# Graph network layers with sorted edges, attention, segment sums and layer norm

A Trainium2 kernel in raw Bass, and a series of changes to it. Each change is traced through the code, then its result is given.

The kernel sorts edge lists with a sorting network on DVE, whose wide strides go through PE transposes into pi, and uses the sorted indices to gather edge rows. While sorting runs, a dense stream normalises the node rows in 49 blocks on three lanes: PE, ACT and DVE each take a part in its steps, PE and DVE from the one list `order`, a few at a time between sort turns. The edge layers then run in 7 blocks of 896 columns on two lanes, with PE matmuls into PSUM, ACT functions, and DVE scans that form the segment sums in T1 and T2. Pool gathers and scatters rows, and SP issues most of the other loads and stores. Counted semaphores such as pe_n, act_n and dve_n order the engines, and `link` makes DVE wait for its own last instruction.

## The inputs

The reference program's inputs, by name, type and shape:

~~~text
x: float32 [100000, 32]
src: int32 [25000]
dst: int32 [25000]
edge_attr_16: float32 [25000, 16]
edge_attr_32: float32 [25000, 32]
edge_weight: float32 [25000]
L0_gnn_W1: float32 [48, 64]
L0_gnn_b1: float32 [64]
L0_gnn_W2: float32 [64, 32]
L0_gnn_b2: float32 [32]
L1_gnn_w: float32 [4, 32, 32]
L1_gnn_fc_w: float32 [1, 64]
L1_gnn_fc_b: float32 [1]
L1_gnn_bias: float32 [32]
L2_gnn_weight: float32 [32, 32]
L3_gnn_eps: float32 [5]
L3_gnn_W1: float32 [5, 32, 32]
L3_gnn_b1: float32 [5, 32]
L3_gnn_W2: float32 [5, 32, 32]
L3_gnn_b2: float32 [5, 32]
~~~

## The kernel

This version passes the check below. Parts that the changes do not touch are left out, as marked.

~~~python
from contextlib import ExitStack
import concourse.bass as bass
from concourse import mybir
F32 = mybir.dt.float32
I32 = mybir.dt.int32
U8 = mybir.dt.uint8
I8 = mybir.dt.int8
ALU = mybir.AluOpType
ACT = mybir.ActivationFunctionType
AXX = mybir.AxisListType.X
P = 128
NODES, EDGES, F = 100000, 25000, 32
C = P // F
NT = -(-EDGES // (C * P))
J = NT * P
ROWS = C * J
KB = 7
NB = NT // KB
W = KB * P
HALF = 32768
SC = HALF // P
EP, ER = 125, 200
ATT = 16 + 32 + 1 + 1
ROW4 = 2 * F
NEG = -1.0e30
EPS = 1e-5
SPLIT, PAD, FAR = 51000.0, 110000.0, 30000.0
HID = 64
GINE = 1
NL = 3 + GINE
DJ = NODES // C
DW = 512
DR = DW // P
ND = -(-DJ // DW)
DL = 3
BG = 14
NW = 9 * C + 5
N_CONST = 12
assert NT % KB == 0 and ROWS % (P * BG) == 0
STEPS = {
    "turn_in": (1, 1, 0, 0, 0), "rows_in": (1, 1, 0, 1, 0), "rows_out": (1, 1, 0, 0, 1), "ln": (2, 3, 1, 0, 0),
    "mlp": (2, 1, 1, 0, 0), "edge": (4, 4, 1, 0, 0), "score": (1, 1, 1, 0, 0), "attend": (8, 0, 5, 0, 0),
    "scale": (1, 1, 1, 0, 0), "to_row4": (2, 2, 1, 0, 0), "from_row4": (2, 4, 0, 0, 0), "final": (1, 3, 2, 0, 0),
}
D_PE, D_ACT, D_DVE = 8, 15, 5
def dense_order():
    order = []
    for k in range(D_PE * (-(-ND // DL)) + 6):
        for lane in range(DL):
            u, n = divmod(k - 3 * lane, D_PE)
            if u >= 0 and DL * u + lane < ND:
                order.append((DL * u + lane, n))
    return order
FILL = (3, 20, 6)
class Count:
    def __init__(self, pe=0, act=0, dve=0, load=0, store=0):
        self.pe, self.act, self.dve, self.load, self.store = pe, act, dve, load, store
def count_steps():
    before, now = {}, [(0,) * 5, (0,) * 5]
    def step(lane, kind, *key):
        assert key not in before
        before[key] = Count(*now[lane])
        now[lane] = tuple(a + b for a, b in zip(now[lane], STEPS[kind]))
    for b in range(NB):
        step(b % 2, "turn_in", "turn", 1, b)
    for L in range(3):
        if L == 1:
# ... lines 68 to 74 left out
        if L == 0:
            for b in range(NB):
                step(b % 2, "turn_in", "turn", 0, b)
        before["back", L] = Count(*now[1])
        for b in range(NB):
# ... lines 80 to 94 left out
def build(nc, x, src, dst, ea16, ea32, ew, w1a, b1a, w2a, b2a, watt, fcw, fcb, batt, wz, wzt, eps, wg, bg, out):
    ctx = ExitStack()
    with ctx:
        def sb(name, shape, dt=F32):
            return ctx.enter_context(nc.sbuf_tensor(name, shape, dt))
        def sem(name):
            return ctx.enter_context(nc.semaphore(name))
        def dram(name, shape, dt=F32):
            return nc.dram_tensor(name, shape, dt, kind="Internal").ap()
# ... lines 104 to 114 left out
        EA = rest[:, :]
        at = [0]
        def part(n):
            a = rest[:, at[0]:at[0] + n]
            at[0] += n
            assert at[0] <= J
            return a
# ... lines 122 to 129 left out
        NS, NE, PF, QB = (sb(n, [P, J], U8) for n in ("not_start", "not_end", "first_seg", "last_seg"))
        RI = [sb(f"rows{i}", [P, W]) for i in range(2)]
        AB = [sb(f"arg{i}", [P, W]) for i in range(2)]
        HB = [sb(f"hid{i}", [P, W]) for i in range(2)]
        X3 = [sb(f"res{i}", [P, W]) for i in range(2)]
        RA = sb("edge_rows", [P, KB * C * ATT])
        mask8 = RA[:, 0:98].bitcast(U8).rearrange("p (m f) -> p m f", m=2)
        G = [RA[:, i * BG * F:(i + 1) * BG * F] for i in range(2)]
# ... lines 138 to 170 left out
        ps = [[ctx.enter_context(nc.psum_tensor(f"ps{l}{u}", [P, 1024], F32)) for u in range(2)] for l in range(2)]
# ... lines 172 to 197 left out
        gx = [sem("x_src_rows"), sem("x_dst_rows")]
        pe_n = [sem("pe_lane0"), sem("pe_lane1")]
        act_n = [sem("act_lane0"), sem("act_lane1")]
        dve_n = [sem("dve_lane0"), sem("dve_lane1")]
# ... lines 202 to 209 left out
        cr_rdy, cr_mm, cr_used = sem("carry_ready"), sem("carry_shifted"), sem("carry_used")
        gs = [sem(f"picked_in{i}") for i in range(C * NT // BG)]
        ss = [sem(f"put_out{i}") for i in range(C * NT // BG)]
        upd_n = sem("updates_out")
        zeroed = sem("zeroed")
# ... lines 215 to 217 left out
        fin = sem("final_put")
        block = ctx.enter_context(nc.Block())
        def blk(t, b):
            return t[:, b * W:(b + 1) * W]
        def rows128(t, b):
            return t.rearrange("(b k p c) w -> b p k (c w)", b=NB, k=KB, p=P, c=C)[b]
        def xrows(t, i):
            j0 = min(i * DW, DJ - DW)
            return t.rearrange("(j c) f -> j (c f)", c=C)[j0:j0 + DW, :].rearrange("(p r) q -> p (r q)", r=DR)
        NA = KB * C * ATT
        att_buf = [T1[:, i * NA:(i + 1) * NA] for i in range(2)]
        N4 = KB * C * ROW4
        r4_buf = [T1[:, i * N4:(i + 1) * N4] for i in range(2)]
        g4_buf = [T2[:, i * N4:(i + 1) * N4] for i in range(2)]
        before, _ = count_steps()
        order = dense_order()
        def kview(t):
            return t.rearrange("p (k w) -> p k w", k=KB)
        def dense_blocks(l):
            return -(-(ND - l) // DL)
        def uses(b):
            return b // 2
        @block.sync
        def _(sp):
            sp.wait_ge(consts, N_CONST)
            sp.wait_ge(w_zero, 1)
            n = 0
            def win(o, i):
                nonlocal n
                sp.dma_start(o, i).then_inc(w_in, 16)
                n += 1
            def column(v):
                return v.rearrange("(f o) -> f o", o=1)
            with nc.allow_non_contiguous_dma(reason="small weights"):
                for c in range(C):
                    q = slice(F * c, F * c + F)
                    g, h = divmod(c, 2)
                    win(wA[q, g, HID * h:HID * h + HID], w1a[0:F, :])
                    win(wE[16 * c:16 * c + 16, g, HID * h:HID * h + HID], w1a[F:F + 16, :])
                    win(wB[HID * h:HID * h + HID, g, q], w2a)
                    win(wat[q, :], watt.rearrange("f h o -> f (h o)"))
                    win(wZ[q, 0, q], wzt)
                    win(wG[q, :, q], wg[:, 8:10, :])
                    win(bg_c[q, :], bg[:, 8:10])
                    win(b2a_c[q, :], column(b2a))
                    win(batt_c[q, :], column(batt))
                for h in range(2):
                    win(b1a_c[HID * h:HID * h + HID, :], column(b1a))
                win(fcr[:, :], fcw.to_broadcast([P, 2 * F]))
                win(fcb_c, fcb.rearrange("(o w) -> o w", o=1).to_broadcast([P, 1]))
                win(eps_g, eps.rearrange("(o w) -> o w", o=1)[:, 4:5].to_broadcast([P, GINE]))
            assert n == NW
            sp.dma_start(nat_src, src.rearrange("(p r) -> p r", r=ER)).then_inc(src_in, 16)
            sp.dma_start(nat_dst, dst.rearrange("(p r) -> p r", r=ER)).then_inc(nat_in, 16)
            sp.dma_start(nat_w, ew.rearrange("(p r) -> p r", r=ER)).then_inc(nat_in, 16)
            sp.dma_start(nat16, ea16.rearrange("(p r) w -> p (r w)", r=ER)).then_inc(nat_in, 16)
            sp.dma_start(nat32, ea32.rearrange("(p r) w -> p (r w)", r=ER)).then_inc(nat_in, 16)
            sp.wait_ge(nat_rows, 4)
            sp.dma_start(attN.rearrange("(p r) w -> p (r w)", r=ER), nat_att).then_inc(attn_out, 16)
            for b in range(NB):
                sp.dma_start(upd.rearrange("(b p r) w -> b p (r w)", b=NB, p=P)[b], RI[0][:, :]).then_inc(zeroed, 16)
# ... lines 279 to 293 left out
            def masks_out(i):
                sp.wait_ge(mask_rdy, i + 1)
                with nc.allow_non_contiguous_dma(reason="rows of 196 bytes"):
                    sp.dma_start(mask_d[i].rearrange("m (p f) -> p m f", p=P), mask8).then_inc(mask_out, 16)
                sp.wait_ge(mask_out, 16 * (i + 1))
            def masks_in(i):
                for m, o in ((0, NS), (1, NE)):
                    for c in range(C):
                        sp.dma_start(o[F * c:F * c + F, :],
                                     mask_d[i][m:m + 1, c * J:(c + 1) * J].to_broadcast([F, J])).then_inc(mask_in, 16)
            def after_list(i, k):
                sp.wait_ge(srt_rdy, k)
                sp.dma_start(list_d.rearrange("(p f) o -> p (f o)", p=P), t0[:, 0:256]).then_inc(srt_out, 16)
                sp.wait_ge(srt_out, 16 * k)
                sp.dma_start(t1[0:98, 0:256].rearrange("q (g p) -> q g p", g=2),
                             list_d.rearrange("n o -> (n o)")[0:ROWS].rearrange("(g q p) -> q g p", g=2, q=98)).then_inc(nb_in, 16)
# ... lines 310 to 320 left out
            def lane_done(l, n):
                if n.pe:
                    sp.wait_ge(pe_n[l], n.pe)
                if n.act:
                    sp.wait_ge(act_n[l], n.act)
                if n.store:
                    sp.wait_ge(st_n[l], 16 * n.store)
            def load(l, n, ap):
                lane_done(l, n)
                sp.dma_start(kview(RI[l][:, :]) if len(ap.shape) == 3 else RI[l][:, :], ap).then_inc(ld_n[l], 16)
            def store(l, n, ap):
                sp.wait_ge(act_n[l], n.act + 1)
                sp.dma_start(ap, kview(RI[l][:, :]) if len(ap.shape) == 3 else RI[l][:, :]).then_inc(st_n[l], 16)
            def edge_rows(b, free):
                free(b)
                sp.dma_start(kview(RA[:, :]), rows128(attS, b)).then_inc(ra_in, 16)
            for L in range(3):
                def read_before(b):
                    if b:
                        sp.wait_ge(act_n[(b - 1) % 2], before["msg", L, b - 1].act + 1)
# ... lines 341 to 351 left out
            def read4(b):
                if b:
                    sp.wait_ge(dve_n[(b - 1) % 2], before["to4", b - 1].dve + 1)
                else:
                    sp.wait_ge(act_n[(NB - 1) % 2], before["msg", 2, NB - 1].act + 1)
# ... lines 357 to 363 left out
        def _(pool):
            done = [0]
            def const(i):
                done[0] += 1
                i.then_inc(consts, 1)
                pool.wait_ge(consts, done[0])
            def bands(t, c, value):
                q = slice(F * c, F * c + F)
                const(nc.gpsimd.memset(t[q, q], value))
# ... lines 373 to 388 left out
            def gather(o, t, index, m, signal):
                nc.gpsimd.indirect_dma_start(
                    out=o, out_offset=None, in_=t, in_offset=bass.IndirectOffsetOnAxis(ap=index[:, m:m + 1], axis=0),
                    bounds_check=t.shape[0] - 1, oob_is_err=False).then_inc(signal, 16)
            def scatter(t, index, m, i, signal):
                nc.gpsimd.indirect_dma_start(
                    out=t, out_offset=bass.IndirectOffsetOnAxis(ap=index[:, m:m + 1], axis=0), in_=i, in_offset=None,
                    bounds_check=t.shape[0] - 1, oob_is_err=False).then_inc(signal, 16)
            def tiles(b):
                return [(k * C + c, c * NT + b * KB + k) for k in range(KB) for c in range(C)]
# ... lines 399 to 414 left out
            def updates(L):
# ... lines 416 to 421 left out
                for i in range(nb + 1):
                    if i < nb:
                        with pool.If(first[i] < ROWS):
                            if i >= 2:
                                pool.wait_ge(ss[i - 2], 16 * BG * (L + 1))
                            for m in range(BG):
                                gather(G[i % 2][:, m * F:(m + 1) * F], table, frm, i * BG + m, gs[i])
                    if i >= 1:
                        with pool.If(first[i - 1] < ROWS):
                            pool.wait_ge(gs[i - 1], 16 * BG * (L + 1))
                            for m in range(BG):
                                scatter(upd, home, (i - 1) * BG + m, G[(i - 1) % 2][:, m * F:(m + 1) * F], ss[i - 1])
                for i in range(nb):
                    with pool.If(first[i] < ROWS):
                        pool.wait_ge(ss[i], 16 * BG * (L + 1))
                pool.sem_inc(upd_n, 1)
            for L in range(3):
                updates(L)
# ... lines 440 to 456 left out
        def _(act):
            def one(i, l):
                i.then_inc(act_n[l], 1)
            def wait_pe(l, v):
                act.wait_ge(pe_n[l], v)
            def copy(l, o, i):
                one(nc.scalar.activation(o, i, ACT.Copy), l)
            def act_rows_in(l, n, o):
                wait_pe(l, n.pe + 1)
                copy(l, o, ps[l][0][:, 0:W])
            def act_rows_out(l, n, free=None):
                wait_pe(l, n.pe + 1)
                if n.store:
                    act.wait_ge(st_n[l], 16 * n.store)
                copy(l, RI[l][:, :], ps[l][1][:, 0:W])
            def act_ln(l, n, shift):
                wait_pe(l, n.pe + 1)
                one(nc.scalar.activation(HB[l][:, :], ps[l][0][:, 0:W], ACT.Square, bias=shift), l)
                wait_pe(l, n.pe + 2)
                one(nc.scalar.activation(HB[l][:, :], ps[l][1][:, 0:W], ACT.Ln, bias=eps_c), l)
                act.wait_ge(act_n[l], n.act + 2)
                one(nc.scalar.activation(HB[l][:, :], HB[l][:, :], ACT.Exp, scale=-0.5), l)
            def act_relu(l, v, o, u, bias):
                wait_pe(l, v)
                one(nc.scalar.activation(o, ps[l][u][:, 0:W], ACT.Relu, bias=bias), l)
            act.wait_ge(nat_in, 16 * 4)
            rows = nat_att.rearrange("p (r w) -> p r w", w=ATT)
            nc.scalar.activation(rows[:, :, 0:16], nat16.rearrange("p (r w) -> p r w", w=16), ACT.Copy).then_inc(nat_rows, 1)
            nc.scalar.activation(rows[:, :, 16:48], nat32.rearrange("p (r w) -> p r w", w=32), ACT.Copy).then_inc(nat_rows, 1)
            nc.scalar.activation(rows[:, :, 48], nat_w, ACT.Copy).then_inc(nat_rows, 1)
            nc.scalar.activation(rows[:, :, 49], nat_dst, ACT.Copy).then_inc(nat_rows, 1)
            act.wait_ge(nat_rows, 4)
            for i in range(DL):
                act.dma_start(dR[i], xrows(x, i)).then_inc(dld[i], 16)
            act.wait_ge(ready, 2)
            def dense_store(i):
                l, u = i % DL, i // DL
                act.wait_ge(ddve[l], D_DVE * (u + 1))
                if i == ND - 1:
                    act.wait_ge(dst_[(i - 1) % DL], 16 * ((i - 1) // DL + 1))
                act.dma_start(xrows(out, i), dX[l]).then_inc(dst_[l], 16)
            def dense(i, n):
                l, u = i % DL, i // DL
                A, H, q = dA[l], dH[l], dP[l]
                pe0, act0, dve0 = D_PE * u, D_ACT * u, D_DVE * u
                def go(o, i_, f, **k):
                    nc.scalar.activation(o, i_, f, **k).then_inc(dact[l], 1)
                def power():
                    go(H, q[0], ACT.Ln, bias=eps_c)
                    act.wait_ge(dact[l], act0 + 3 * n - 3)
                    go(H, H, ACT.Exp, scale=-0.5)
# ... lines 508 to 520 left out
                elif n in (3, 4):
                    act.wait_ge(ddve[l], dve0 + n - 2)
                    go(H, A, ACT.Square, bias=cb_c if n == 3 else zero_c)
                    act.wait_ge(dpe[l], pe0 + n + 1)
                    power()
# ... lines 526 to 531 left out
                else:
                    v = inv[:, l * 4 * DR:(l + 1) * 4 * DR]
                    act.wait_ge(dpe[l], pe0 + 8)
                    go(H, q[1], ACT.Square)
                    act.wait_ge(ddve[l], dve0 + 4)
                    go(v, v, ACT.Ln, bias=eps_c, scale=1.0 / F)
                    act.wait_ge(dact[l], act0 + 14)
                    go(v, v, ACT.Exp, scale=-0.5)
# ... lines 540 to 543 left out
            def turn_in(s, o):
                for b in range(NB):
                    act_rows_in(b % 2, before["turn", s, b], blk(o, b))
# ... lines 547 to 619 left out
        def _(pe):
            def mm(o, w, i, start=True, stop=True):
                for a, e in ((0, 512), (512, W)):
                    r = nc.tensor.matmul(o[:, a:e], w, i[:, a:e], start=start, stop=stop)
                return r
            def begin(l, n):
                if n.act:
                    pe.wait_ge(act_n[l], n.act)
                if n.dve:
                    pe.wait_ge(dve_n[l], n.dve)
            def turn_tiles(l, u, tile, rows=P):
                for k in range(KB):
                    r = nc.tensor.transpose(ps[l][u][0:rows, k * P:(k + 1) * P], tile(k), ident[:, :])
                r.then_inc(pe_n[l], 1)
            def pe_rows_in(l, n):
                begin(l, n)
                pe.wait_ge(ld_n[l], 16 * (n.load + 1))
                turn_tiles(l, 0, lambda k: RI[l][:, k * P:(k + 1) * P])
            def pe_rows_out(l, n, t):
                begin(l, n)
                turn_tiles(l, 1, lambda k: t[:, k * P:(k + 1) * P])
            def pe_ln(l, n, t, a=None, wa=None):
                begin(l, n)
                r = mm(ps[l][0], center[:, :], t, stop=a is None)
                if a is not None:
                    r = mm(ps[l][0], wa, a, start=False)
                r.then_inc(pe_n[l], 1)
                pe.wait_ge(act_n[l], n.act + 1)
                mm(ps[l][1], mean[:, :], HB[l][:, :]).then_inc(pe_n[l], 1)
            def pe_mlp(l, n, g, t, a=None):
                begin(l, n)
                r = mm(ps[l][0], wX[:, g, :], t, stop=a is None)
                if a is not None:
                    r = mm(ps[l][0], wG[:, 2 * g, :], a, start=False)
                r.then_inc(pe_n[l], 1)
                pe.wait_ge(act_n[l], n.act + 1)
                mm(ps[l][1], wG[:, 2 * g + 1, :], HB[l][:, :]).then_inc(pe_n[l], 1)
            def dense(i, n):
                l, u = i % DL, i // DL
# ... lines 659 to 685 left out
            at = [0]
            def dense_some(k):
                for i, n in order[at[0]:at[0] + k]:
                    dense(i, n)
                at[0] += k
            def pe_final(l, n, t, a):
                begin(l, n)
                for k in range(KB):
                    o = ps[l][0][:, k * P:(k + 1) * P]
                    nc.tensor.matmul(o, t[:, k * P:(k + 1) * P], center[:, :], start=True, stop=False)
                    r = nc.tensor.matmul(o, a[:, k * P:(k + 1) * P], center[:, :], start=False, stop=True)
                r.then_inc(pe_n[l], 1)
            turns = [0]
            def net_turn(t, w):
                turns[0] += 1
                pe.wait_ge(turn_rdy, turns[0])
                for a in range(0, w, P):
                    r = nc.tensor.transpose(pi[:, a:a + P], t[:, a:a + P], ident[:, :])
                r.then_inc(turned, 1)
                dense_some(FILL[0] if turns[0] <= 14 else FILL[2])
# ... lines 706 to 720 left out
            def small_wait():
                small[0] += 1
                pe.wait_ge(small_rdy, small[0])
            def index_tiles(arrays):
                small_wait()
                for o, t in enumerate(arrays):
                    for g in range(2):
                        r = nc.tensor.transpose(pi[:, 256 * o + 98 * g:256 * o + 98 * g + 98],
                                                t[0:98, g * P:(g + 1) * P], ident[0:98, 0:98])
                r.then_inc(small_mm, 1)
# ... lines 731 to 745 left out
            pe.wait_ge(consts, N_CONST)
            pe.wait_ge(ready, 1)
            nc.tensor.matmul(pi[:, 0:P], wZ[:, 0, :], center[:, :], start=True, stop=True)
            nc.tensor.matmul(pi[:, P:P + 1], center[:, :], batt_c, start=True, stop=True).then_inc(wz_mm, 1)
            pe.wait_ge(ready, 2)
            net_sort(1, 15)
            index_tiles((t0, t1, t2))
# ... lines 753 to 760 left out
            pe.wait_ge(idx_rdy, 3)
            pe.wait_ge(ready, 3)
            for l in range(DL):
                pe.wait_ge(dact[l], D_ACT * dense_blocks(l))
                pe.wait_ge(ddve[l], D_DVE * dense_blocks(l))
            def turn_in(s, rows):
                pe.wait_ge(gx[s], 16 * C * NT)
                for b in range(NB):
                    begin(b % 2, before["turn", s, b])
                    turn_tiles(b % 2, 0, lambda k: rows[:, b * W + k * P:b * W + (k + 1) * P])
            turn_in(1, D)
            shifts = [0]
            def carries(w):
                for i in range(C - 1):
                    if shifts[0]:
                        pe.wait_ge(cr_used, shifts[0])
                    shifts[0] += 1
                    pe.wait_ge(cr_rdy, shifts[0])
                    nc.tensor.matmul(pc[:, 0:1], w[:, :], ctmp, start=True, stop=True).then_inc(cr_mm, 1)
                pe.wait_ge(cr_used, shifts[0])
            for L in range(3):
                fb, bb = (T2, T1) if L == 1 else (T1, T2)
                if L == 1:
                    for b in range(NB):
                        l = b % 2
                        begin(l, before["score", b])
                        mm(ps[l][0], wSc[:, 0, :], blk(S, b), stop=False)
                        mm(ps[l][0], wSc[:, 1, :], blk(D, b), start=False).then_inc(pe_n[l], 1)
                    begin(1, before["msg", L, 1])
                    for w in (shf, shb, shf, shb):
                        carries(w)
                for b in range(NB):
                    l, n = b % 2, before["msg", L, b]
                    if L == 0:
# ... lines 795 to 797 left out
                        for g in range(2):
                            o = ps[l][1 - g]
                            pe.wait_ge(act_n[l], n.act + 2)
                            mm(o, wA[:, g, :], blk(D, b), stop=False)
                            mm(o, wE[:, g, :], AB[l][0:64, :], start=False).then_inc(pe_n[l], 1)
                        pe.wait_ge(act_n[l], n.act + 4)
                        mm(ps[l][1], wB[:, 0, :], HB[l][:, :], stop=False)
                        mm(ps[l][1], wB[:, 1, :], X3[l][:, :], start=False).then_inc(pe_n[l], 1)
                    elif L == 1:
                        begin(l, n)
                        pe.wait_ge(att_rdy, b + 1)
                        for h in range(4):
                            if h:
                                pe.wait_ge(dve_n[l], n.dve + h)
                            mm(ps[l][0], wSel[:, h, :], blk(T1, b)).then_inc(pe_n[l], 1)
                            pe.wait_ge(dve_n[l], n.dve + h + 1)
                            mm(ps[l][1], wH[:, h, :], HB[l][:, :], start=(h == 0), stop=(h == 3)).then_inc(pe_n[l], 1)
                    elif L == 2:
                        begin(l, n)
# ... lines 817 to 857 left out
        def _(dve):
            v = nc.vector
            chain = [0]
            def link(i):
                chain[0] += 1
                i.then_inc(dchain, 1)
                dve.wait_ge(dchain, chain[0])
# ... lines 865 to 868 left out
            dve.wait_ge(consts, N_CONST)
            dve.wait_ge(w_in, 16 * NW)
            v.memset(eps_c, EPS)
            v.tensor_tensor(center[:, :], ident[:, :], mean[:, :], ALU.subtract)
# ... lines 873 to 891 left out
            dve.sem_inc(ready, 1)
            dve.wait_ge(wz_mm, 1)
            v.tensor_copy(wZ[:, 1, :], pi[:, 0:P])
            link(v.tensor_copy(cb_c, pi[:, P:P + 1]))
# ... lines 896 to 903 left out
            def pack(field, low, o):
                link(v.tensor_copy(o.bitcast(I32), field))
                link(v.tensor_copy(low.bitcast(I32), low))
                link(v.tensor_scalar(o.bitcast(I32), o.bitcast(I32), 15, None, ALU.logical_shift_left))
                link(v.tensor_tensor(o.bitcast(I32), o.bitcast(I32), low.bitcast(I32), ALU.bitwise_or))
# ... lines 909 to 917 left out
            def field_of(bits, o):
                link(v.tensor_scalar(o.bitcast(I32), bits.bitcast(I32), 15, None, ALU.logical_shift_right))
                link(v.tensor_copy(o, o.bitcast(I32)))
# ... lines 921 to 931 left out
            def to_row(pos, o, a):
                link(v.tensor_scalar(o, pos, 4.0, None, ALU.mult))
                for c in range(1, C):
                    link(v.tensor_scalar(a, pos, float(c * J), float(C * J - 1), ALU.is_ge, ALU.mult))
                    link(v.tensor_tensor(o, o, a, ALU.subtract))
            def dense(i, n):
                l, u = i % DL, i // DL
                A, H, X, q = dA[l], dH[l], dX[l], dP[l]
                act0 = D_ACT * u
                if n in (2, 3, 4):
                    dve.wait_ge(dact[l], act0 + (4, 7, 10)[n - 2])
                    if n == 4 and u:
                        dve.wait_ge(dst_[l], 16 * u)
                    v.scalar_tensor_tensor(out=X if n == 4 else A, in0=q[1] if n == 2 else A, scalar=cb_c if n == 3 else zero_c,
                                           in1=H, op0=ALU.add, op1=ALU.mult).then_inc(ddve[l], 1)
                elif n == 7:
                    s_ = inv[:, l * 4 * DR:(l + 1) * 4 * DR]
                    dve.wait_ge(dact[l], act0 + 13)
                    v.tensor_reduce(s_, H.rearrange("p (m f) -> p m f", f=F), AXX, ALU.add).then_inc(ddve[l], 1)
                    dve.wait_ge(dact[l], act0 + 15)
                    v.tensor_tensor(X.rearrange("p (m f) -> p m f", f=F), q[1].rearrange("p (m f) -> p m f", f=F),
                                    s_.rearrange("p (m o) -> p m o", o=1).to_broadcast([P, C * DR, F]), ALU.mult).then_inc(ddve[l], 1)
            at, owed = [0], [0]
            def dense_some(k):
                for i, n in order[at[0]:at[0] + k]:
                    dense(i, n)
                at[0] += k
            turns = [0]
            def net_turn(cur, o, w):
                turns[0] += 1
                dve.sem_inc(turn_rdy, 1)
                dense_some(owed[0])
                owed[0] = FILL[0] if turns[0] <= 14 else FILL[2]
                dve.wait_ge(turned, turns[0])
                link(v.tensor_copy(o[:, 0:w], pi[:, 0:w]))
            def compare(i, o, w, s):
                a = i[:, 0:w].rearrange("p (g two s) -> p g two s", two=2, s=s)
                b = o[:, 0:w].rearrange("p (g two s) -> p g two s", two=2, s=s)
                v.tensor_tensor(b[:, :, 0, :], a[:, :, 0, :], a[:, :, 1, :], ALU.min)
                link(v.tensor_tensor(b[:, :, 1, :], a[:, :, 0, :], a[:, :, 1, :], ALU.max))
            def merge_bits(cur, o, w, nbits):
                net_turn(cur, o, w)
                cur, o = o, cur
                for s in reversed(range(nbits)):
                    compare(cur, o, w, 2 ** s)
                    cur, o = o, cur
                net_turn(cur, o, w)
                cur, o = o, cur
                for s in reversed(range(8)):
                    compare(cur, o, w, 2 ** s)
                    cur, o = o, cur
                return cur, o
            def net_sort(h, top):
                w = h * SC
                cur, o = va, vb
                for k in range(1, top + 1):
                    link(v.tensor_tensor(cur[:, 0:w], cur[:, 0:w], flips[:, k - 1, 0:w], ALU.mult))
                    if k == 16:
                        v.tensor_tensor(o[:, 0:SC], cur[:, 0:SC], cur[:, SC:w], ALU.min)
                        link(v.tensor_tensor(o[:, SC:w], cur[:, 0:SC], cur[:, SC:w], ALU.max))
                        cur, o = o, cur
                    if k > 8:
                        cur, o = merge_bits(cur, o, w, min(k, 15) - 8)
                    else:
                        for s in reversed(range(k)):
# ... lines 997 to 1000 left out
            def small_mms():
                dense_some(owed[0])
                owed[0] = 0
                small[0] += 1
                dve.sem_inc(small_rdy, 1)
                dve.wait_ge(small_mm, small[0])
            dve.wait_ge(src_in, 16)
            key, pay = t0[:, 0:SC], t1[:, 0:SC]
            link(v.memset(key, PAD))
            link(v.tensor_scalar(key[0:EP, 0:ER], nat_src, 1000.0, None, ALU.add))
            link(v.memset(pay, 0.0))
            link(v.tensor_copy(pay[:, 0:C * NT], eid[:, :]))
            link(v.tensor_copy(pay[:, ER - 4:ER], frm[:, 0:4]))
            encode(key, pay, va[:, 0:SC], t2[:, 0:SC], t3[:, 0:SC])
            r = net_sort(1, 15)
            link(v.tensor_copy(srt[0], r[:, 0:SC]))
            dve.sem_inc(srt_rdy, 1)
            def after_sort(i, loads):
                dve.wait_ge(nb_in, 16 * loads)
# ... lines 1020 to 1024 left out
                link(v.tensor_tensor(mask8[:, 1, :], cur, nxt, ALU.is_equal))
                dve.sem_inc(mask_rdy, 1)
                k, low, a, b = va[0:98, 0:SC], va[0:98, SC:2 * SC], vb[0:98, 0:SC], vb[0:98, SC:2 * SC]
                end = t3[0:98, 0:SC]
                field_of(t0[0:98, 0:SC], k)
                field_of(t1[0:98, 0:SC], a)
                link(v.tensor_tensor(end, k, a, ALU.not_equal))
                decode(t0[0:98, 0:SC], k, low, a, b)
                key, uniq, p_ = t0[0:98, 0:SC], t1[0:98, 0:SC], t2[0:98, 0:SC]
                link(v.tensor_scalar(key, k, -1000.0, None, ALU.add))
                link(v.tensor_scalar(uniq, key, -500000.0, None, ALU.add))
                link(v.tensor_tensor(uniq, uniq, end, ALU.mult))
                link(v.tensor_scalar(uniq, uniq, 500000.0, None, ALU.add))
                link(v.tensor_scalar(key, key, float(NODES - 1), None, ALU.min))
                if i == 0:
                    link(v.tensor_scalar(p_, low, float(EDGES - 1), None, ALU.min))
                else:
                    link(v.tensor_scalar(low, low, -1.0, 0.0, ALU.add, ALU.max))
                    to_row(low, p_, a)
                small_mms()
            after_sort(0, 5)
            v.tensor_copy(sG[:, :], pi[:, 0:196])
            v.tensor_copy(sU[:, :], pi[:, 256:452])
            link(v.tensor_copy(eI[:, :], pi[:, 512:708]))
            dve.sem_inc(idx_rdy, 1)
            def read_masks(i):
                dve.wait_ge(mask_in, 16 * 2 * C * (i + 1))
                link(v.memset(NE[P - F:P, J - 1:J], 0.0))
                v.tensor_tensor_scan(PF[:, :], NS[:, :], NS[:, :], 1.0, ALU.mult, ALU.min)
                link(v.tensor_tensor_scan(QB[:, ::-1], NE[:, ::-1], NE[:, ::-1], 1.0, ALU.mult, ALU.min))
            read_masks(0)
            dense_some(owed[0])
            owed[0] = 0
            dstf = home[:, :].bitcast(F32)
            for b in range(NB):
                dve.wait_ge(ga[b % 2], 16 * C * KB * (uses(b) + 1))
                v.tensor_copy(dstf.rearrange("p (c k) -> p k c", c=C)[:, b * KB:(b + 1) * KB, :],
                              att_buf[b % 2].rearrange("p (k c w) -> p k c w", k=KB, c=C)[:, :, :, ATT - 1]).then_inc(dcol, 1)
                dense_some(FILL[1])
            dve.wait_ge(dcol, NB)
            v.tensor_copy(dG[:, :], dstf).then_inc(dcol, 1)
            dve.wait_ge(dcol, NB + 1)
            link(v.memset(key, PAD))
            link(v.tensor_scalar(key[:, 0:C * NT], dstf, 1000.0, None, ALU.add))
            last = key[:, C * NT - 1:C * NT]
            link(v.tensor_scalar(spare, pos1[:, C * NT - 1:C * NT], float(EDGES), None, ALU.is_gt))
            link(v.tensor_scalar(ctmp, last, -1.0, PAD, ALU.mult, ALU.add))
            link(v.tensor_tensor(ctmp, ctmp, spare, ALU.mult))
            link(v.tensor_tensor(last, last, ctmp, ALU.add))
            link(v.memset(pay, 0.0))
# ... lines 1075 to 1077 left out
            link(v.tensor_copy(srt[1], r[:, 0:SC]))
            dve.sem_inc(srt_rdy, 1)
            after_sort(1, 10)
            v.tensor_copy(dUI[:, :], pi[:, 256:452])
            link(v.tensor_copy(jI[:, :], pi[:, 512:708]))
            dve.sem_inc(idx_rdy, 1)
            def net_join(tab, query, i, loads):
                x0 = t0[:, 0:SC]
# ... lines 1086 to 1152 left out
            def one(i, l):
                i.then_inc(dve_n[l], 1)
            def ln_out(l, n, o, shift):
                dve.wait_ge(act_n[l], n.act + 3)
                one(v.scalar_tensor_tensor(out=o, in0=ps[l][0][:, 0:W], scalar=shift, in1=HB[l][:, :],
                                           op0=ALU.add, op1=ALU.mult), l)
            def mlp_out(l, n, g, o):
                dve.wait_ge(pe_n[l], n.pe + 2)
                one(v.tensor_scalar(o, ps[l][1][:, 0:W], bg_c[:, 2 * g + 1:2 * g + 2], 0.0, ALU.add, ALU.max), l)
            shifts = [0]
# ... lines 1163 to 1177 left out
            def scan_block(o, i, mask, b, back):
                d = slice(None, None, -1) if back else slice(None)
                first = b == (NB - 1 if back else 0)
                at = (b + 1) * W if back else b * W - 1
                link(v.tensor_tensor_scan(blk(o, b)[:, d], blk(mask, b)[:, d], blk(i, b)[:, d],
                                          0.0 if first else o[:, at:at + 1], ALU.mult, ALU.add))
            def max_block(o, i, mask, b, back):
                d = slice(None, None, -1) if back else slice(None)
                first = b == (NB - 1 if back else 0)
                at = (b + 1) * W if back else b * W - 1
                link(v.tensor_scalar(X3[0][:, :], blk(mask, b), -NEG, NEG, ALU.mult, ALU.add))
                link(v.tensor_tensor_scan(blk(o, b)[:, d], X3[0][:, d], blk(i, b)[:, d],
                                          NEG if first else o[:, at:at + 1], ALU.add, ALU.max))
            def max_fix(o, prod, b):
                link(v.tensor_scalar(X3[0][:, :], blk(prod, b), -NEG, NEG, ALU.mult, ALU.add))
                link(v.scalar_tensor_tensor(out=blk(o, b), in0=X3[0][:, :], scalar=carry, in1=blk(o, b), op0=ALU.add, op1=ALU.max))
            def sum_fix(o, prod, b):
                return v.scalar_tensor_tensor(out=blk(o, b), in0=blk(prod, b), scalar=carry, in1=blk(o, b),
                                              op0=ALU.mult, op1=ALU.add)
            def back_sums(o, i):
                for b in reversed(range(NB)):
                    link(v.scalar_tensor_tensor(out=blk(o, b), in0=blk(NE, b), scalar=0.0, in1=blk(i, b),
                                                op0=ALU.is_equal, op1=ALU.mult))
                    scan_block(o, o, NE, b, True)
                carries(o[:, 0:1], QB[:, 0:1], False)
# ... lines 1203 to 1213 left out
            for L in range(4):
                fb, bb = (T2, T1) if L == 1 else (T1, T2)
                if L == 1:
# ... lines 1217 to 1232 left out
                    for b in range(NB):
                        max_fix(T2, QB, b)
                        v.tensor_tensor(blk(T1, b), blk(T1, b), blk(T2, b), ALU.subtract).then_inc(e_rdy, 1)
                    for b in range(NB):
                        dve.wait_ge(e_exp, b + 1)
# ... lines 1238 to 1246 left out
                for b in range(NB):
                    l, n = b % 2, before["msg", L, b] if L < 3 else None
                    if L == 0:
                        dve.wait_ge(pe_n[l], n.pe + 4)
                        one(v.tensor_scalar(blk(T1, b), ps[l][1][:, 0:W], b2a_c, None, ALU.add), l)
                        dve.wait_ge(dve_n[l], n.dve + 1)
                    elif L == 1:
                        for h in range(4):
                            dve.wait_ge(pe_n[l], n.pe + 2 * h + 1)
                            one(v.tensor_tensor(HB[l][:, :], blk(D, b), ps[l][0][:, 0:W], ALU.mult), l)
                        dve.wait_ge(pe_n[l], n.pe + 8)
                        one(v.tensor_copy(blk(T2, b), ps[l][1][:, 0:W]), l)
                        dve.wait_ge(dve_n[l], n.dve + 5)
                    elif L == 2:
                        dve.wait_ge(pe_n[l], n.pe + 1)
                        one(v.tensor_tensor(blk(T1, b), blk(D, b), ps[l][0][:, 0:W], ALU.mult), l)
                        dve.wait_ge(dve_n[l], n.dve + 1)
                    else:
                        dve.wait_ge(act_n[l], before["from4", b].act + 3)
                    scan_block(fb, fb, NS, b, False)
                carries(fb[:, J - 1:J], PF[:, J - 1:J], False)
                for b in range(NB):
                    sum_fix(fb, PF, b).then_inc(fix_n, 1)
                dve.wait_ge(fix_n, (L + 1) * NB)
                if L == 0:
                    for l in range(2):
                        dve.wait_ge(pe_n[l], before["turn", 0, NB - 2 + (l + NB) % 2].pe + 1)
                back_sums(bb, fb)
                for b in range(NB):
                    sum_fix(bb, QB, b).then_inc(tot_n, 1)
                if L == 3:
                    break
                shift = cb_c if L == 1 else zero_c
                for name, t in (("local", S), ("other", D)):
                    for b in range(NB):
                        ln_out(b % 2, before[name, L, b], blk(t, b), shift)
                for l in range(2):
                    dve.wait_ge(dve_n[l], before["other", L, NB - 2 + (l + NB) % 2].dve + 1)
                if L == 2:
                    for b in range(NB):
                        l, n = b % 2, before["to4", b]
                        dve.wait_ge(pe_n[l], n.pe + 1)
                        if b >= 2:
                            dve.wait_ge(r4_out[l], 16 * uses(b))
                        dve.wait_ge(ra_in, 16 * (2 * NB + b + 1))
                        one(v.tensor_tensor(r4_buf[l].rearrange("p (m w) -> p m w", w=ROW4)[:, :, 0:F],
                                            ps[l][0][:, 0:W].rearrange("p (m f) -> p m f", f=F),
                                            RA[:, :].rearrange("p (m w) -> p m w", w=ATT)[:, :, 16:16 + F], ALU.add), l)
                    finals(0, S)
                    read_masks(1)
            finals(1, D)
def kernel(**inputs):
# ... lines 1299 to 1304 left out
    laid = [
        ("x", a["x"]), ("src", a["src"]), ("dst", a["dst"]), ("ea16", a["edge_attr_16"]), ("ea32", a["edge_attr_32"]),
        ("ew", a["edge_weight"]), ("w1a", a["L0_gnn_W1"]), ("b1a", a["L0_gnn_b1"]), ("w2a", a["L0_gnn_W2"]),
        ("b2a", a["L0_gnn_b2"]), ("watt", a["L1_gnn_w"].transpose(1, 0, 2)), ("fcw", a["L1_gnn_fc_w"]),
        ("fcb", a["L1_gnn_fc_b"]), ("batt", a["L1_gnn_bias"]), ("wz", a["L2_gnn_weight"]),
# ... lines 1310 to 1314 left out
    for name, v in laid:
        v = _np.ascontiguousarray(v)
        arrays[f"in_{name}"] = v
        args.append(nc.dram_tensor(f"in_{name}", v.shape, _mybir.dt.from_np(v.dtype), kind="ExternalInput").ap())
    args.append(nc.dram_tensor("out_0", (NODES, F), F32, kind="ExternalOutput").ap())
# ... lines 1320 to 1323 left out
~~~

## The check

Each version is built for the chip and then run in the instruction-level simulator with its race detector on. The run must end, and the outputs must be finite and agree with the reference within bounds. A version can fail by a data race (a PSUM bank conflict among them), a semaphore race, a deadlock, NaN or inf, wrong values, a read of memory that it has not written, or a refusal by the build. The simulator fills memory that was never written with NaN and refuses most reads of bytes that still belong to an earlier tile.

## Change 1, to the kernel above

~~~diff
--- before.py
+++ after.py
@@ -479,6 +479,7 @@
             def act_relu(l, v, o, u, bias):
                 wait_pe(l, v)
                 one(nc.scalar.activation(o, ps[l][u][:, 0:W], ACT.Relu, bias=bias), l)
+            act.preload_act_table_set("natural_log_exp_and_others")
             act.wait_ge(nat_in, 16 * 4)
             rows = nat_att.rearrange("p (r w) -> p r w", w=ATT)
             nc.scalar.activation(rows[:, :, 0:16], nat16.rearrange("p (r w) -> p r w", w=16), ACT.Copy).then_inc(nat_rows, 1)
@@ -969,6 +970,9 @@
                 b = o[:, 0:w].rearrange("p (g two s) -> p g two s", two=2, s=s)
                 v.tensor_tensor(b[:, :, 0, :], a[:, :, 0, :], a[:, :, 1, :], ALU.min)
                 link(v.tensor_tensor(b[:, :, 1, :], a[:, :, 0, :], a[:, :, 1, :], ALU.max))
+                if owed[0]:
+                    dense_some(1)
+                    owed[0] -= 1
             def merge_bits(cur, o, w, nbits):
                 net_turn(cur, o, w)
                 cur, o = o, cur
@@ -1047,6 +1051,33 @@
             v.tensor_copy(sU[:, :], pi[:, 256:452])
             link(v.tensor_copy(eI[:, :], pi[:, 512:708]))
             dve.sem_inc(idx_rdy, 1)
+            dve.wait_ge(w_in, 16 * NW)
+            v.memset(eps_c, EPS)
+            v.tensor_tensor(center[:, :], ident[:, :], mean[:, :], ALU.subtract)
+            v.memset(shf[:, :], 1.0)
+            for h in range(4):
+                for c in range(C):
+                    q = slice(F * c, F * c + F)
+                    v.tensor_scalar(wH[q, h, q], wat[q, F * h:F * h + F], 0.25, None, ALU.mult)
+                link(v.tensor_copy(wSel[:, h, :].rearrange("p (c f) -> p c f", f=F),
+                                   ident[:, :].rearrange("p (c f) -> p c f", f=F)[:, :, h:h + 1].to_broadcast([P, C, F])))
+            for s in range(2):
+                link(v.tensor_tensor(wtmp[:, :].rearrange("p (h o) -> p h o", h=4), wat[:, :].rearrange("p (h o) -> p h o", h=4),
+                                     fcr[:, s * F:(s + 1) * F].rearrange("p (h o) -> p h o", h=1).to_broadcast([P, 4, F]), ALU.mult))
+                link(v.tensor_reduce(inv[:, 0:4], wtmp[:, :].rearrange("p (h o) -> p h o", h=4), AXX, ALU.add))
+                for c in range(C):
+                    q = slice(F * c, F * c + F)
+                    link(v.tensor_copy(wSc[q, s, F * c:F * c + 4], inv[q, 0:4]))
+            link(v.tensor_scalar(eps_g, eps_g, 1.0, None, ALU.add))
+            for g in range(GINE):
+                link(v.tensor_scalar(wX[:, g, :], wG[:, 2 * g, :], eps_g[:, g:g + 1], None, ALU.mult))
+            link(v.memset(shb[:, :], 0.0))
+            link(v.tensor_copy(shb[:, 0:P - F], ident[:, F:P]))
+            dve.sem_inc(ready, 1)
+            dve.wait_ge(wz_mm, 1)
+            v.tensor_copy(wZ[:, 1, :], pi[:, 0:P])
+            link(v.tensor_copy(cb_c, pi[:, P:P + 1]))
+            dve.sem_inc(ready, 1)
             def read_masks(i):
                 dve.wait_ge(mask_in, 16 * 2 * C * (i + 1))
                 link(v.memset(NE[P - F:P, J - 1:J], 0.0))
~~~

The change preloads the natural_log_exp_and_others table on ACT, runs owed dense steps singly inside compare, and adds a weight-preparation block, with two increments of ready, after the first idx_rdy increment. Two things are to be checked: whether pi holds the wz_mm products when the added copies fill wZ[:, 1, :] and cb_c, and whether each dense step in compare waits only on signals reachable before the next turn_rdy.

PE forms the products once, in `pi[:, 0:P]` and `pi[:, P:P + 1]`, and increments wz_mm once. The sort turns then reuse pi, and `index_tiles((t0, t1, t2))` fills its columns 0:196. The added `dve.wait_ge(wz_mm, 1)` is met already, so wZ[:, 1, :] and cb_c receive transposed index lists. That is a real fault, but it stands at the end of the block.

In the first sort PE issues a turn's three steps after `r.then_inc(turned, 1)` and before its next wait on turn_rdy. DVE runs an owed step in compare after `turned`, so every owed step's partners are reachable.

The block's third instruction rewrites center. Fourteen turns of three have used 42 of 392 dense steps; the 43rd is block 6, n = 1, lane 0. DVE's last wait on PE is small_mm, and the block waits on w_in, long complete, never on dpe. The dense stream normalises with center (its cb_c is `center` times `batt_c`), so PE's read is unordered with this write: a data race. The bytes of center are equal, so that write alone would spare a chip; the later copies would not.

Verdict: it fails with a data race.

Result: the version failed with a data race.

~~~text
RaceCondition: Single-core race (core 0)
WRITE(center) without proper synchronization with prior op READ(center) which is PE instruction #128, but this WRITE is only synchronized with PE instructions through #127.
Prior Instruction I-10792 :  PE Matmult wait:S[dense_dve0]>=10 out=[dt.float32@ps00_set+512:[[1024, 128], [1, 512]]] in=[dt.float32@big_set+512:[[25088, 128], [1, 512]], dt.float32@center_set:[[128, 128], [1, 128]]] start_tensor_calc=True stop_tensor_calc=True tile_size=(128, 128) tile_position=(0, 0)  update:S[dense_pe0]++1
Current Instruction I-15006 : DVE TensorTensor out=[dt.float32@center_set:[[128, 128], [1, 128]]] in=[dt.float32@ident_set:[[128, 128], [1, 128]], dt.float32@mean_set:[[128, 128], [1, 128]]] op=AluOpType.subtract 
~~~

## Change 2, to the kernel above

~~~diff
--- before.py
+++ after.py
@@ -969,6 +969,9 @@
                 b = o[:, 0:w].rearrange("p (g two s) -> p g two s", two=2, s=s)
                 v.tensor_tensor(b[:, :, 0, :], a[:, :, 0, :], a[:, :, 1, :], ALU.min)
                 link(v.tensor_tensor(b[:, :, 1, :], a[:, :, 0, :], a[:, :, 1, :], ALU.max))
+                if owed[0]:
+                    dense_some(1)
+                    owed[0] -= 1
             def merge_bits(cur, o, w, nbits):
                 net_turn(cur, o, w)
                 cur, o = o, cur
@@ -1047,6 +1050,33 @@
             v.tensor_copy(sU[:, :], pi[:, 256:452])
             link(v.tensor_copy(eI[:, :], pi[:, 512:708]))
             dve.sem_inc(idx_rdy, 1)
+            dve.wait_ge(w_in, 16 * NW)
+            v.memset(eps_c, EPS)
+            v.tensor_tensor(center[:, :], ident[:, :], mean[:, :], ALU.subtract)
+            v.memset(shf[:, :], 1.0)
+            for h in range(4):
+                for c in range(C):
+                    q = slice(F * c, F * c + F)
+                    v.tensor_scalar(wH[q, h, q], wat[q, F * h:F * h + F], 0.25, None, ALU.mult)
+                link(v.tensor_copy(wSel[:, h, :].rearrange("p (c f) -> p c f", f=F),
+                                   ident[:, :].rearrange("p (c f) -> p c f", f=F)[:, :, h:h + 1].to_broadcast([P, C, F])))
+            for s in range(2):
+                link(v.tensor_tensor(wtmp[:, :].rearrange("p (h o) -> p h o", h=4), wat[:, :].rearrange("p (h o) -> p h o", h=4),
+                                     fcr[:, s * F:(s + 1) * F].rearrange("p (h o) -> p h o", h=1).to_broadcast([P, 4, F]), ALU.mult))
+                link(v.tensor_reduce(inv[:, 0:4], wtmp[:, :].rearrange("p (h o) -> p h o", h=4), AXX, ALU.add))
+                for c in range(C):
+                    q = slice(F * c, F * c + F)
+                    link(v.tensor_copy(wSc[q, s, F * c:F * c + 4], inv[q, 0:4]))
+            link(v.tensor_scalar(eps_g, eps_g, 1.0, None, ALU.add))
+            for g in range(GINE):
+                link(v.tensor_scalar(wX[:, g, :], wG[:, 2 * g, :], eps_g[:, g:g + 1], None, ALU.mult))
+            link(v.memset(shb[:, :], 0.0))
+            link(v.tensor_copy(shb[:, 0:P - F], ident[:, F:P]))
+            dve.sem_inc(ready, 1)
+            dve.wait_ge(wz_mm, 1)
+            v.tensor_copy(wZ[:, 1, :], pi[:, 0:P])
+            link(v.tensor_copy(cb_c, pi[:, P:P + 1]))
+            dve.sem_inc(ready, 1)
             def read_masks(i):
                 dve.wait_ge(mask_in, 16 * 2 * C * (i + 1))
                 link(v.memset(NE[P - F:P, J - 1:J], 0.0))
~~~

The change lets compare run one owed dense step at a time and adds a weight-preparation block, ending in two increments of ready, after the first idx_rdy increment on DVE. Two things are to be checked: whether the dense steps taken in compare keep the order that PE and ACT follow, and whether center, eps_g, wZ and cb_c hold their intended values for every reader once the added block has run.

DVE's `dense_some` slices `order` from at[0], whatever the slice length. Each `net_turn` of the first sort sets owed to 3, compare spends it singly, and the next `net_turn` takes any remainder. Seven merges (k = 9 to 15) of two turns give 42 steps, the number PE takes at three per turn, in the same list order. The order holds.

The added block begins `dve.wait_ge(w_in, 16 * NW)`, a count already met when center was first built. It then writes center a second time. DVE last heard from PE through small_mm; the block has no wait on dpe. The dense stream has 350 of 392 steps left, next block 6, n = 1, on lane 0, and it normalises on PE with center, whose product with batt_c is its cb_c. PE's matmul read and DVE's write are unordered, which is a data race.

Those bytes do not change, so center alone would spare a chip. The later copies would not: wz_mm is already 1, and pi columns 0:196 hold transposed index lists, so wZ and cb_c turn wrong. The write to center comes first.

Verdict: it fails with a data race.

Result: the version failed with a data race.

~~~text
RaceCondition: Single-core race (core 0)
WRITE(center) without proper synchronization with prior op READ(center) which is PE instruction #128, but this WRITE is only synchronized with PE instructions through #127.
Prior Instruction I-10791 :  PE Matmult wait:S[dense_dve0]>=10 out=[dt.float32@ps00_set+512:[[1024, 128], [1, 512]]] in=[dt.float32@big_set+512:[[25088, 128], [1, 512]], dt.float32@center_set:[[128, 128], [1, 128]]] start_tensor_calc=True stop_tensor_calc=True tile_size=(128, 128) tile_position=(0, 0)  update:S[dense_pe0]++1
Current Instruction I-15005 : DVE TensorTensor out=[dt.float32@center_set:[[128, 128], [1, 128]]] in=[dt.float32@ident_set:[[128, 128], [1, 128]], dt.float32@mean_set:[[128, 128], [1, 128]]] op=AluOpType.subtract 
~~~

## Change 3, to the kernel above

~~~diff
--- before.py
+++ after.py
@@ -239,6 +239,11 @@
             return b // 2
         @block.sync
         def _(sp):
+            sp.dma_start(nat_src, src.rearrange("(p r) -> p r", r=ER)).then_inc(src_in, 16)
+            sp.dma_start(nat_dst, dst.rearrange("(p r) -> p r", r=ER)).then_inc(nat_in, 16)
+            sp.dma_start(nat_w, ew.rearrange("(p r) -> p r", r=ER)).then_inc(nat_in, 16)
+            sp.dma_start(nat16, ea16.rearrange("(p r) w -> p (r w)", r=ER)).then_inc(nat_in, 16)
+            sp.dma_start(nat32, ea32.rearrange("(p r) w -> p (r w)", r=ER)).then_inc(nat_in, 16)
             sp.wait_ge(consts, N_CONST)
             sp.wait_ge(w_zero, 1)
             n = 0
@@ -479,6 +484,7 @@
             def act_relu(l, v, o, u, bias):
                 wait_pe(l, v)
                 one(nc.scalar.activation(o, ps[l][u][:, 0:W], ACT.Relu, bias=bias), l)
+            act.preload_act_table_set("natural_log_exp_and_others")
             act.wait_ge(nat_in, 16 * 4)
             rows = nat_att.rearrange("p (r w) -> p r w", w=ATT)
             nc.scalar.activation(rows[:, :, 0:16], nat16.rearrange("p (r w) -> p r w", w=16), ACT.Copy).then_inc(nat_rows, 1)
~~~

The change issues the five loads of nat_src, nat_dst, nat_w, nat16 and nat32 at the head of the sync stream, keeps the later five, and preloads an ACT table set. Two things are to be checked: whether no load writes a nat buffer while readers released by src_in and nat_in use it, and whether those buffers are free of other writers before consts and w_zero are reached.

SP now issues the load of nat_src twice, first at its head and again after the weight loads. Between them stand waits on consts and w_zero and 41 `win` loads (NW = 9 * 4 + 5). None of these waits on src_in. The Trainium skill's DMA page says that two DMAs through the same engine and queue are not ordered in their writes; a wait on the first one's full completion count is what orders them. The second write of nat_src is therefore unordered with the first, a data race at the first repeated load. DVE, released by `dve.wait_ge(src_in, 16)`, may also read while the second load writes.

At the second place, the loads increment src_in and nat_in, so reaching consts and w_zero says nothing about them. The writer that collides is SP's own repeat.

Both loads carry the same bytes, so that overlap alone would leave nat_src right on a chip. The repeated nat_in loads, issued next, are worse. With 125 partitions a load uses 5 engines and the sequencer posts the other 11 counts at once. Eight loads post 88, while ACT waits for 64, so that wait no longer proves that data landed.

Verdict: it fails with a data race.

Result: the version failed with a data race.

~~~text
RaceCondition: Single-core race (core 0)
WRITE(big) without proper synchronization with prior op WRITE(big) that updates src_in to 16, but this WRITE only waited on src_in >= 0. Both are SDMA packets (numbered per (queue, engine) ring, over the whole run, in the order their producers registered them): prior is packets on HWDGE queue of SP (qSPDynamicHW) engines 0,1,2,3,4 (#0 on engine 0); current is packets on HWDGE queue of SP (qSPDynamicHW) engines 0,1,2,3,4 (#46 on engine 0): same ring (engine 0), but no packet from #0 up to (not including) #46 carries DMB or WB, and a bit on the later packet itself orders nothing before it. Remed [cut]
[cut]
~~~
